# Moving the relation-type term of the second graph layer out of its closing matmul chain into the first pass, with a DRAM round trip per tile

A Trainium2 kernel in raw Bass, reviewed for correctness before it was run.

## The reference

~~~python
import numpy as np
import jax
import jax.numpy as jnp
def _softmax(x, axis=-1):
    return jax.nn.softmax(x, axis=axis)
def _gelu(x):
    return jax.nn.gelu(x, approximate=True)
def _silu(x):
    return jax.nn.silu(x)
def _sigmoid(x):
    return jax.nn.sigmoid(x)
def _layernorm(x, axis=-1, eps=1e-05):
    m = jnp.mean(x, axis=axis, keepdims=True)
    v = jnp.var(x, axis=axis, keepdims=True)
    return (x - m) / jnp.sqrt(v + eps)
def _scatter_add(tgt, idx, src, axis=0):
    return tgt.at[idx].add(src)
def _segment_sum(src, seg, n):
    return jax.ops.segment_sum(src, seg, n)
kernel_name = 'mk_gnn_resnorm_d2_gnn_r8_638852'
def setup_inputs(seed: int=0):
    np.random.seed(seed)
    _w = jnp.asarray
    def _rec_inputs():
        import jax
        import jax.numpy as jnp
        _gk = jax.random.key(seed)
        x = -0.000202 + 1 * jax.random.normal(jax.random.fold_in(_gk, 1), (6250, 128), jnp.float32)
        src = jax.random.randint(jax.random.fold_in(_gk, 2), (200000,), 0, 6250, jnp.int32)
        dst = jax.random.randint(jax.random.fold_in(_gk, 3), (200000,), 0, 6250, jnp.int32)
        _o = jnp.argsort(dst, stable=True)
        src = src[_o]
        dst = dst[_o]
        edge_type_200 = jax.random.randint(jax.random.fold_in(_gk, 13), (200000,), 0, 200, jnp.int32)
        return (x, src, dst, edge_type_200)
    x, src, dst, edge_type_200 = _rec_inputs()
    def _L0_gnn_setup():
        import jax, jax.numpy as jnp
        import numpy as np
        N, E, D, R = (6250, 100000, 128, 200)
        key = jax.random.key(seed)
        ks = jax.random.split(key, 8)
        h = jax.random.normal(ks[0], (N, D), jnp.float32)
        emb_rel = jax.random.normal(ks[1], (R, D), jnp.float32)
        loop_weight = jax.random.normal(ks[2], (D, D), jnp.float32) * 0.05
        attn_fc_w = jax.random.normal(ks[3], (D, 3 * D), jnp.float32) * 0.05
        attn_fc2_w = jax.random.normal(ks[4], (1, D), jnp.float32) * 0.05
        src = jax.random.randint(ks[5], (E,), 0, N)
        dst = jax.random.randint(ks[6], (E,), 0, N)
        etype = jax.random.randint(ks[7], (E,), 0, R)
        return {'h': h, 'emb_rel': emb_rel, 'loop_weight': loop_weight, 'attn_fc_w': attn_fc_w, 'attn_fc2_w': attn_fc2_w, 'src': src, 'dst': dst, 'etype': etype}
    _L0_gnn_all = _L0_gnn_setup()
    _L0_gnn_in = {k: v for k, v in _L0_gnn_all.items() if k in ('emb_rel', 'loop_weight', 'attn_fc_w', 'attn_fc2_w')}
    del _L0_gnn_all
    def _L1_gnn_setup():
        import jax, jax.numpy as jnp
        import numpy as np
        N_NODES = 12500
        N_EDGES = 80000
        N_RELS = 200
        D = 128
        RRELU_SLOPE = (1.0 / 8.0 + 1.0 / 3.0) / 2.0
        def rrelu(x):
            return jnp.where(x >= 0, x, x * RRELU_SLOPE)
        def _layer(h, e_h, src, dst, iso_mask, norm, W_r, W_sl, W_el):
            self_msg = jnp.where(iso_mask[:, None], h @ W_el, h @ W_sl)
            msg = (e_h + h[src]) @ W_r
            agg = jax.ops.segment_sum(msg, dst, num_segments=h.shape[0])
            return rrelu(agg * norm + self_msg)
        key = jax.random.key(seed)
        ks = jax.random.split(key, 12)
        inp = {'ent_embed': jax.random.normal(ks[0], (N_NODES, D), dtype=jnp.float32), 'rel_embed': jax.random.normal(ks[1], (N_RELS, D), dtype=jnp.float32), 'norm': jax.random.uniform(ks[2], (N_NODES, 1), dtype=jnp.float32), 'src': jax.random.randint(ks[3], (N_EDGES,), 0, N_NODES), 'dst': jax.random.randint(ks[4], (N_EDGES,), 0, N_NODES), 'rel_id': jax.random.randint(ks[5], (N_EDGES,), 0, N_RELS)}
        scale = 1.0 / np.sqrt(D)
        for i, name in enumerate(['W_r1', 'W_sl1', 'W_el1', 'W_r2', 'W_sl2', 'W_el2']):
            inp[name] = jax.random.uniform(ks[6 + i], (D, D), dtype=jnp.float32, minval=-scale, maxval=scale)
        return inp
    _L1_gnn_all = _L1_gnn_setup()
    _L1_gnn_in = {k: v for k, v in _L1_gnn_all.items() if k in ('rel_embed', 'W_r1', 'W_sl1', 'W_el1', 'W_r2', 'W_sl2', 'W_el2')}
    del _L1_gnn_all
    return {'x': x, 'src': src, 'dst': dst, 'edge_type_200': edge_type_200, 'L0_gnn_emb_rel': _L0_gnn_in['emb_rel'], 'L0_gnn_loop_weight': _L0_gnn_in['loop_weight'], 'L0_gnn_attn_fc_w': _L0_gnn_in['attn_fc_w'], 'L0_gnn_attn_fc2_w': _L0_gnn_in['attn_fc2_w'], 'L1_gnn_rel_embed': _L1_gnn_in['rel_embed'], 'L1_gnn_W_r1': _L1_gnn_in['W_r1'], 'L1_gnn_W_sl1': _L1_gnn_in['W_sl1'], 'L1_gnn_W_el1': _L1_gnn_in['W_el1'], 'L1_gnn_W_r2': _L1_gnn_in['W_r2'], 'L1_gnn_W_sl2': _L1_gnn_in['W_sl2'], 'L1_gnn_W_el2': _L1_gnn_in['W_el2']}
def reference(x, src, dst, edge_type_200, L0_gnn_emb_rel, L0_gnn_loop_weight, L0_gnn_attn_fc_w, L0_gnn_attn_fc2_w, L1_gnn_rel_embed, L1_gnn_W_r1, L1_gnn_W_sl1, L1_gnn_W_el1, L1_gnn_W_r2, L1_gnn_W_sl2, L1_gnn_W_el2):
    import jax
    import jax.numpy as jnp
    def _L0_gnn_ref(h, emb_rel, loop_weight, attn_fc_w, attn_fc2_w, src, dst, etype):
        import jax, jax.numpy as jnp
        import numpy as np
        N, E, D, R = (6250, 100000, 128, 200)
        num_nodes = h.shape[0]
        Ws, Wd, Wr = jnp.split(attn_fc_w, 3, axis=1)
        hs = h[src]
        a = hs @ Ws.T + h[dst] @ Wd.T + emb_rel[etype] @ Wr.T
        e = jax.nn.leaky_relu((a @ attn_fc2_w.T)[:, 0], 0.01)
        m = jax.ops.segment_max(e, dst, num_segments=num_nodes)
        w = jnp.exp(e - m[dst])
        denom = jax.ops.segment_sum(w, dst, num_segments=num_nodes)
        alpha = w / denom[dst]
        agg = jax.ops.segment_sum(alpha[:, None] * hs, dst, num_segments=num_nodes)
        deg = jax.ops.segment_sum(jnp.ones_like(e), dst, num_segments=num_nodes)
        agg = jnp.where(deg[:, None] > 0, agg, h)
        return agg + h @ loop_weight
    def _L1_gnn_ref(ent_embed, rel_embed, norm, src, dst, rel_id, W_r1, W_sl1, W_el1, W_r2, W_sl2, W_el2):
        import jax, jax.numpy as jnp
        import numpy as np
        N_NODES = 12500
        N_EDGES = 80000
        N_RELS = 200
        D = 128
        RRELU_SLOPE = (1.0 / 8.0 + 1.0 / 3.0) / 2.0
        def rrelu(x):
            return jnp.where(x >= 0, x, x * RRELU_SLOPE)
        def _layer(h, e_h, src, dst, iso_mask, norm, W_r, W_sl, W_el):
            self_msg = jnp.where(iso_mask[:, None], h @ W_el, h @ W_sl)
            msg = (e_h + h[src]) @ W_r
            agg = jax.ops.segment_sum(msg, dst, num_segments=h.shape[0])
            return rrelu(agg * norm + self_msg)
        num_nodes = ent_embed.shape[0]
        e_h = rel_embed[rel_id]
        in_deg = jax.ops.segment_sum(jnp.ones_like(dst), dst, num_segments=num_nodes)
        iso_mask = in_deg == 0
        h = ent_embed
        for W_r, W_sl, W_el in [(W_r1, W_sl1, W_el1), (W_r2, W_sl2, W_el2)]:
            h = _layer(h, e_h, src, dst, iso_mask, norm, W_r, W_sl, W_el)
        return h
    deg = jnp.maximum(jax.ops.segment_sum(jnp.ones(dst.shape, jnp.float32), dst, num_segments=6250), 1.0)
    deg_isqrt = deg ** (-0.5)
    x = _layernorm(x + _L0_gnn_ref(x, L0_gnn_emb_rel, L0_gnn_loop_weight, L0_gnn_attn_fc_w, L0_gnn_attn_fc2_w, src, dst, edge_type_200), axis=-1)
    x = _layernorm(x + _L1_gnn_ref(x, L1_gnn_rel_embed, deg_isqrt[:, None], src, dst, edge_type_200, L1_gnn_W_r1, L1_gnn_W_sl1, L1_gnn_W_el1, L1_gnn_W_r2, L1_gnn_W_sl2, L1_gnn_W_el2), axis=-1)
    return x
_drawn_inputs = setup_inputs
def setup_inputs(seed=0):
    import zlib
    import numpy as np
    out = dict(_drawn_inputs(seed))
    spreads = {}
    factors = {}
    for name, (base, spread) in spreads.items():
        noise = np.random.default_rng([zlib.crc32(name.encode()), seed]).standard_normal(out[name].shape)
        drawn = base * np.exp(spread * noise) if base else spread * noise
        out[name] = jnp.asarray(drawn.astype(out[name].dtype))
    for name, factor in factors.items():
        out[name] = (out[name] * factor).astype(out[name].dtype)
    return out
~~~

## The kernel before

This version passed the check below.

Parts that the change does not touch are left out, as marked.

~~~python
from contextlib import ExitStack, contextmanager
import concourse.bass as bass
from concourse import mybir
F32 = mybir.dt.float32
BF16 = mybir.dt.bfloat16
I32 = mybir.dt.int32
I16 = mybir.dt.int16
ALU = mybir.AluOpType
ACT = mybir.ActivationFunctionType
AX = mybir.AxisListType.X
P = 128
N, D, R, E = 6250, 128, 200, 200000
R2 = R - P
TN = 125
NT = N // TN
PAIRS = NT // 2
C = 33
HC = C // 2
WIN = C * P
GRAN = 32
EP = 125
EW = E // EP
NS = EW // GRAN
HW = 132
CUTS = ((0, 112), (112, EP))
G = 5
KG = N // G
TG = TN // G
GC = 2
GW = GC * P // GRAN
GB = 128
NGB = -(-KG // GB)
KGP = NGB * GB
HI = NT
CW = G * HI
GROUPS = (4, 4, 4, 4, 3, 3, 3)
JB = max(GROUPS)
BT = len(GROUPS)
GROUP_AT = [sum(GROUPS[:j_]) for j_ in range(BT)]
BCH = JB * GC
HGR = 32
NHG = KGP // HGR
HNODES = HGR * G
XP = 25
NXP = NT // XP
QB = 4
QK = 4
QW = WIN // (QB * QK)
RING = 12
BIG = 1e30
SHIFT = 128.0
NBK = 2
RD = 4
HS = HI + 2
HH = HS // 2
ND3 = 3 * D
SLOPE = (1.0 / 8.0 + 1.0 / 3.0) / 2.0
EPS = 1e-5
NBMAX = -(-E // WIN)
PADW = -(-(NBMAX * WIN) // P) - E // P + 1
PAD = P * PADW
NODST = 16383.0
GRP = 4
NG = -(-C // GRP)
TGRP = 8
NTG = -(-C // TGRP)
L0_LINKS = 37
SLEN = 20
EARLY, DONE_TO = {}, [t_ + 1 for t_ in range(NT)]
for t_ in range(12, NT - 2):
    room = min(SLEN, (HI - 1 - t_) * ND3 // TN - 3)
    r_ = max(range(2, 34), key=lambda r: (min(room, t_ - DONE_TO[r]), -r))
    n_ = min(room, t_ - DONE_TO[r_])
    if n_ >= 5:
        EARLY[t_] = (r_, DONE_TO[r_], DONE_TO[r_] + n_)
        DONE_TO[r_] += n_
EARLY_TILES = sorted(EARLY)
PIECES = []
for t_ in range(NT - 1):
    for h_ in range(DONE_TO[t_], HI, HH):
        PIECES.append((0, t_, h_, min(h_ + HH, HI)))
LOWER = len(PIECES)
for t_ in range(NT):
    PIECES += [(1, t_, 0, HH), (1, t_, HH, HS)]
PIECES_TO = []
for m_, (k_, t_, h_, e_) in enumerate(PIECES):
    if e_ == (HI if k_ == 0 else HS):
        PIECES_TO.append(m_ + 1)
assert EP * EW == E and NS * GRAN == EW and NT * TN == N and KG * G == N and TG * G == TN and sum(GROUPS) == TG and JB <= 4
assert QB * QK * QW == WIN and QW % C == 0 and CW <= 256 and NXP * XP == NT and NBMAX * WIN <= E + PAD
SEQ = {}
for k_ in range(QK):
    SEQ["dr", 0, k_] = len(SEQ)
SEQ["types", 0] = len(SEQ)
SEQ["turned", 0] = len(SEQ)
for t_ in range(NT):
    if t_ + 1 < NT:
        for k_ in range(QK):
            SEQ["dr", t_ + 1, k_] = len(SEQ)
    if t_ == 0:
        SEQ["types", 1] = len(SEQ)
        SEQ["turned", 1] = len(SEQ)
# ... lines 103 to 130 left out
def build(nc, x, src, dst, etype, emb_rel, loop_w, fc_w, fc2_w, rel_emb, W_r, W_sl, W_el, out):
    ctx = ExitStack()
    with ctx:
        def sb(name, shape, dt=F32):
            return ctx.enter_context(nc.sbuf_tensor(name, shape, dt))
        def sem(name):
            return ctx.enter_context(nc.semaphore(name))
        def dram(name, shape, dt):
            return nc.dram_tensor(name, shape, dt, kind="Internal").ap()
        d16, e16 = dram("dst16", (E,), I16), dram("etype16", (E,), I16)
        rec = dram("edge_records", (E // GRAN + 6, 2 * GRAN), F32)
        starts = dram("group_starts", (KGP + 8,), F32)
        drs = dram("edge_terms", (2, 3, WIN), F32)
        counts = dram("counts", (NT, P, HS * TN), BF16)
        x1d = dram("dense_input", (N, D), F32)
        rows0 = dram("rows0", (N, HW), F32)
        srcp, dstp, etp = (dram(n, (E + PAD,), I32) for n in ("src_padded", "dst_padded", "etype_padded"))
        table = [dram("rows_general", (N, HW), F32), dram("rows1", (N, D), F32), dram("rows2", (N, D), F32)]
        AW = 46464
        arena = sb("arena", [P, AW])
        at_ = [0]
        def here(word):
            at_[0] = word
        def carve(shape, dt=F32):
            n = 1
            for d_ in shape[1:]:
                n *= d_
            size = n
            n = n if dt in (F32, I32) else -(-n // 2)
            v_ = arena[:, at_[0]:at_[0] + n]
            at_[0] += n
            assert at_[0] <= AW, at_[0]
# ... lines 163 to 170 left out
        ROWS_AT = at_[0]
        rows = carve([P, 2, C, HW])
        hot = carve([P, RING, P])
        HOTB_AT = at_[0]
        hotb = carve([P, C, P], BF16)
        TOH_AT = at_[0]
        toh = carve([P, C, R], BF16)
        LIST_AT = at_[0]
        dB = carve([P, WIN], I16)
        eB = carve([P, WIN], I16)
        tohT0 = carve([P, WIN], BF16)
        drow = carve([P, QK, QW])
        AT_AT = at_[0]
        AT = carve([P, HI, TN], BF16)
        OHM_AT = at_[0]
        ohm = carve([P, 2, BCH, CW], BF16)
        ohl = carve([P, 2, BCH, P], BF16)
        ctb = carve([P, 2, 2, TN], BF16)
        yr = carve([P, 2, D])
        hotT, tohT1 = dB.bitcast(BF16), eB.bitcast(BF16)
        here(0)
        xs = carve([P, NT, HW])
        dall = carve([P, EW], I32)
        wfc = carve([P, ND3])
        embr = carve([P, 2, D])
        relr = carve([P, 2, D])
        relT = carve([P, R])
        assert at_[0] <= 9600
        here(9600)
        smp = carve([P, 4, NS])
        pf = carve([P, HGR + 2])
        tst = carve([P, 4, NT + 2])
# ... lines 203 to 205 left out
        IDX_AT = 16000 - 2 * KGP
        SRC_AT = at_[0]
        srcl = carve([P, EW], I32)
        REC_AT = at_[0]
# ... lines 210 to 237 left out
        thr_i = carve([P, NT + 1], I32)
        pcol_i = carve([P, 1], I32)
        kcol_i = carve([P, NGB], I32)
        here(OHM_AT)
        ohh = carve([P, NS, NHG], BF16)
        olt = carve([P, NS, HGR + 2], BF16)
        here(ROWS_AT)
        hs1 = carve([P, NT, ND3], BF16)
        hs = [hs0, hs1]
        here(HOTB_AT)
        h1r = carve([P, 4, D])
        yo = carve([P, 4, D])
        here(LIST_AT)
        ring = carve([P, RD, HH, TN], BF16)
        assert at_[0] <= AT_AT
        mv = sb("mv", [P, NT, 2])
        rstd = sb("rstd", [P, NT])
        degs = sb("degs", [P, NT])
        norm = sb("norm", [P, NT])
        iso = sb("iso", [P, NT])
        niso = sb("niso", [P, NT])
        srcw = sb("srcw", [P, 2, C], I32)
        dstw = sb("dstw", [P, 2, C], I32)
        etw = sb("etw", [P, 2, C], I32)
        xt = sb("xt", [P, 3, D])
# ... lines 263 to 269 left out
        FS = sb("FS", [P, C])
        LS = sb("LS", [P, C])
# ... lines 272 to 277 left out
        M = sb("M", [P, C])
# ... lines 279 to 283 left out
        XY = sb("XY", [1, 2, P])
# ... lines 285 to 320 left out
        bank01 = [ctx.enter_context(nc.psum_tensor(f"bank{i}", [P, 512], F32)) for i in range(2)]
        pair = [ctx.enter_context(nc.psum_tensor(f"pair{i}", [P, 1024], F32)) for i in range(NBK)]
        bank67 = [ctx.enter_context(nc.psum_tensor(f"bank{i}", [P, 512], F32)) for i in (6, 7)]
# ... lines 324 to 329 left out
        S = {}
# ... lines 331 to 334 left out
        def s(name):
            if name not in S:
                S[name] = s(spare.pop()) if name.startswith("g_") else sem(name)
            return S[name]
        def seq(*key):
            return SEQ[key]
        def early_counts(n):
# ... lines 342 to 390 left out
        ROWS_STORED = 16 * 2 * NXP
        def sp_fast(sp):
# ... lines 393 to 401 left out
            def load_wide(t, first):
                if t >= 1:
                    sp.wait_ge(s("pb"), seq("dr", t - 1, QK - 1) + 1)
                for a, w in ((d16, dB), (e16, eB)):
                    sp.dma_start(w[:], a[bass.ds(first, WIN)].partition_broadcast(P)).then_inc(s("ld_wide"), 16)
            def reshape_terms(t):
                sp.wait_ge(s("ev"), seq("dr", t, QK - 1) + 1)
                for b in range(QB):
                    sp.dma_start(drs[t % 2, :, b * QK * QW:(b + 1) * QK * QW], drow[GRAN * b:GRAN * b + 3].rearrange("p k w -> p (k w)"))\
# ... lines 411 to 415 left out
            def store_counts(t):
                sp.wait_ge(s("ev"), seq("cnt", t, BT - 1) + 1)
                sp.dma_start(counts[t][:, 0:HI * TN], AT[:, :, :].rearrange("p h d -> p (h d)")).then_inc(s("at_stored"), 16)
                sp.wait_ge(s("ev"), seq("turned", t) + 1)
                sp.dma_start(counts[t][:, HI * TN:HS * TN], ctb[:, t % 2, :, :].rearrange("p h d -> p (h d)")).then_inc(s("at_stored"), 16)
            def store_x1(t):
                sp.wait_ge(s("x1_ready"), t + 1)
                sp.dma_start(x1d[t * TN:(t + 1) * TN], yr[0:TN, t % 2, :]).then_inc(s("x1_stored"), 16)
            def load_early(t):
                r, h0, h1 = EARLY[t]
                e = EARLY_TILES.index(t)
                if e >= 1:
                    sp.wait_ge(s("pb"), seq("early", EARLY_TILES[e - 1]) + 1)
                sp.wait_ge(s("at_stored"), 32 * (r + 1))
                sp.dma_start(early_counts(h1 - h0).rearrange("p h d -> p (h d)"), counts[r][:, h0 * TN:h1 * TN]).then_inc(s("ld_early"), 16)
# ... lines 431 to 448 left out
            for t in range(NT):
                if t + 2 < NT:
                    f2 = load_lists(t + 2)
                    load_wide(t + 2, f2)
                if t in EARLY:
                    load_early(t)
                if t + 1 < NT:
                    reshape_terms(t + 1)
                else:
                    for m in range(RD):
                        load_piece(m)
                if t < NT - 1:
                    store_x1(t)
                store_counts(t)
            store_x1(NT - 1)
            for m in range(RD, len(PIECES)):
                load_piece(m)
        def pool_shared(pool):
            pool.iota(iota_i[:], [[1, 256]], base=0, channel_multiplier=0).then_inc(s("iotas"), 1)
            pool.iota(thr_i[:], [[TN, NT + 1]], base=0, channel_multiplier=0).then_inc(s("iotas"), 1)
            pool.iota(kcol_i[:], [[CW * GB, NGB]], base=0, channel_multiplier=CW).then_inc(s("iotas"), 1)
            pool.iota(pcol_i[:], [[0, 1]], base=0, channel_multiplier=1).then_inc(s("iotas"), 1)
            pool.memset(ident[:], 0.0).then_inc(s("pool_c"), 1)
            pool.memset(tri[:], 0.0).then_inc(s("pool_c"), 1)
            pool.wait_ge(s("pool_c"), 1)
# ... lines 474 to 483 left out
        def pool_fast(pool):
            pool.wait_ge(s("st_rows"), ROWS_STORED)
            for t in range(1, NT):
                q = t % 2
                pool.wait_ge(s("ld_w%d" % q), 48 * (t // 2 + 1) - (0 if q else 16))
                if t == 2:
                    pool.wait_ge(s("st_rec"), 48)
# ... lines 491 to 514 left out
                act.activation(xs[0:EP, k * XP:(k + 1) * XP, 0:D], xin[0:EP, k * XP:(k + 1) * XP, :], ACT.Copy).then_inc(s("xs_copied"), 1)
            act.wait_ge(s("ld_et"), 32)
            act.activation(e16s[0:EP], etl[0:EP], ACT.Copy, bias=SHIFT).then_inc(s("e16_ready"), 1)
        def act_evac(act, n, o, i):
            act.wait_ge(s("pb"), n + 1)
            act.activation(o, i, ACT.Copy).then_inc(s("ev"), 1)
        def act_fast(act):
            def terms(t):
                if t >= 1:
                    act.wait_ge(s("dr_stored"), 16 * QB * t)
                for k in range(QK):
                    n = seq("dr", t, k)
                    act_evac(act, n, drow[0:99, k, :], slot(n)[0:99, 0:QW])
            def types_in(t):
                n = seq("types", t)
                act_evac(act, n, ctd[0:TN, :], slot(n)[0:TN, 0:R])
            def types(t):
                n = seq("turned", t)
                b_ = slot(n)
                act.wait_ge(s("pb"), n + 1)
                if t >= 2:
                    act.wait_ge(s("at_stored"), 32 * (t - 1))
                    act.wait_ge(s("pd0"), t - 1)
                act.activation(ctb[:, t % 2, 0, :], b_[:, 0:TN], ACT.Copy)
                act.activation(ctb[0:R2, t % 2, 1, :], b_[0:R2, P:P + TN], ACT.Copy).then_inc(s("ev"), 1)
            def batch(t, j):
                if j == 0 and t >= 1:
                    act.wait_ge(s("at_stored"), 32 * t)
                    act.wait_ge(s("pd0"), t)
# ... lines 544 to 547 left out
                else:
                    two, one = groups_of(n, w)
                    act.wait_ge(s("pb"), n + 1)
                    act.activation(AT[:, :, d0:d0 + 2 * G], two, ACT.Copy)
                    act.activation(AT[:, :, d0 + 2 * G:d0 + 3 * G], one, ACT.Copy).then_inc(s("ev"), 1)
# ... lines 553 to 564 left out
            def node_a(k, t):
                n = k * NT + t
                b_ = bank[6] if k == 0 else bank[2 + n % 2]
                act.wait_ge(s("nm"), n + 1)
                act.activation(hs[k][0:TN, t, 0:D], b_[0:TN, 2 * D:ND3], ACT.Copy).then_inc(s("h0"), 1)
                if n >= 2:
                    act.wait_ge(s("res_set"), n - 1)
                act.activation(slt[0:TN, n % 2, :], b_[0:TN, D:2 * D], ACT.Copy, scale=niso[0:TN, t:t + 1]).then_inc(s("h0"), 1)
            def node_b(k, t):
                n = k * NT + t
                act.wait_ge(s("r1"), n + 1)
                act.activation(hs[k][0:TN, t, D:2 * D], tmp[0:TN, n % 2, :], ACT.Copy).then_inc(s("h1"), 1)
            def load_x1(t):
                if t >= 3:
                    act.wait_ge(s("x1_used"), t - 2)
                act.dma_start(xt[0:TN, t % 3, :], x1d[t * TN:(t + 1) * TN]).then_inc(s("ld_x1%d" % (t % 3)), 16)
            def store_out(t):
                act.wait_ge(s("o_ready"), t + 1)
                act.dma_start(out[t * TN:(t + 1) * TN], yo[0:TN, t % 4, :]).then_inc(s("out%d" % (t % 4)), 16)
            act.wait_ge(s("relT_ps"), 1)
            act.activation(relT[:], bank[2][:, 0:R], ACT.Copy).then_inc(s("relT_c"), 1)
            self_in(0)
            terms(0)
            types_in(0)
            types(0)
            for t in range(NT):
                if t + 1 < NT:
                    self_in(t + 1)
                if t >= 1:
# ... lines 594 to 621 left out
                elif t < NT - 1:
# ... lines 623 to 632 left out
                    node_a(0, t)
                else:
                    roots(t)
                    node_t(t)
                    node_a(0, t)
            node_b(0, NT - 1)
            node_t(NT)
            for t in range(NT):
                if t + 1 < NT:
                    node_t(NT + t + 1)
                node_a(1, t)
                node_b(1, t)
            act.wait_ge(s("x1_stored"), 16 * NT)
            for t in range(3):
                load_x1(t)
            for t in range(NT):
                act.wait_ge(s("var2"), t + 1)
                act.activation(rstd[0:TN, t:t + 1], mv[0:TN, t, 1:2], ACT.Sqrt, bias=epst[0:TN, 0:1]).then_inc(s("rs2"), 1)
                if t >= 1:
                    store_out(t - 1)
                if t >= 1 and t + 2 < NT:
                    load_x1(t + 2)
            store_out(NT - 1)
            for j in range(4):
                act.wait_ge(s("out%d" % j), 16 * len(range(j, NT, 4)))
        def pe_shared(pe):
# ... lines 659 to 670 left out
        def pe_fast(pe):
            pe.wait_ge(s("consts"), 2)
            pe.wait_ge(s("ld_wgt"), 16 * 8)
            def self_in(t):
                pe.wait_ge(s("ld_xt%d" % (t % 3)), 16 * (t // 3 + 1))
                if t >= 1:
                    pe.wait_ge(s("self_used"), t)
                pe.transpose(bank[1][:, 0:TN], xt[0:TN, t % 3, :], ident[0:TN, 0:TN]).then_inc(s("xT"), 1)
            def self_out(t):
                pe.wait_ge(s("xTc"), t + 1)
                pe.matmul(bank[1][0:TN, P:P + D + 1], nT[:, 0, 0:TN], wlp[:, 0:D + 1], start=True, stop=True).then_inc(s("self_ps"), 1)
            def before(n):
                if n >= NBK:
                    pe.wait_ge(s("ev"), n - NBK + 1)
                return slot(n)
            def terms(t):
                pe.wait_ge(s("hotT_ready"), t + 1)
                for k in range(QK):
                    n = seq("dr", t, k)
                    b_ = before(n)
                    for b in range(QB):
                        o = b_[GRAN * b:GRAN * b + 3, 0:QW]
                        cs = slice((b * QK + k) * QW, (b * QK + k + 1) * QW)
                        pe.matmul(o, Zd[0:TN, t % 2, 0:3], hotT[0:TN, cs], start=True, stop=False)
                        pe.matmul(o, Zr[:, 0, 0:3], tohT0[:, cs], start=False, stop=False)
                        r = pe.matmul(o, Zr[0:R2, 1, 0:3], tohT1[0:R2, cs], start=False, stop=True)
                    r.then_inc(s("pb"), 1)
            def types_in(t):
                n = seq("types", t)
                b_ = before(n)
                pe.wait_ge(s("hot_ready"), t + 1)
                for c in range(C):
                    r = pe.matmul(b_[0:TN, 0:R], hotb[:, c, 0:TN], toh[:, c, :], start=(c == 0), stop=(c == C - 1))
                r.then_inc(s("pb"), 1)
            def types(t):
                n = seq("turned", t)
                b_ = before(n)
                pe.wait_ge(s("ev"), seq("types", t) + 1)
                pe.matmul(b_[:, 0:TN], ctd[0:TN, 0:P], identb[0:TN, 0:TN], start=True, stop=True)
                pe.matmul(b_[0:R2, P:P + TN], ctd[0:TN, P:R], identb[0:TN, 0:TN], start=True, stop=True).then_inc(s("pb"), 1)
            def degree(t):
                pe.wait_ge(s("ev"), seq("turned", t) + 1)
                o = sums[0:TN, D + 2:D + 3]
                pe.matmul(o, ctb[:, t % 2, 0, :], onesb[:, 0:1], start=True, stop=False)
                pe.matmul(o, ctb[0:R2, t % 2, 1, :], onesb[0:R2, 0:1], start=False, stop=True)
            def batch(t, j):
# ... lines 717 to 720 left out
                for gi in range(GROUPS[j]):
                    for c in range(GC):
                        r = pe.matmul(group_of(n, gi), ohl[:, sl, gi * GC + c, :], ohm[:, sl, gi * GC + c, :],
                                      start=(c == 0), stop=(c == GC - 1))
                r.then_inc(s("pb"), 1)
            def early(t):
                r_, h0, h1 = EARLY[t]
# ... lines 728 to 732 left out
                for h in range(h0, h1):
                    r = pe.matmul(b_[0:TN, 0:ND3], held[0:TN, h - h0, :], hs0[0:TN, h, :], start=(h == h0), stop=(h == h1 - 1))
                r.then_inc(s("pb"), 1)
            def x1_in(t):
                pe.wait_ge(s("x1_ready"), t + 1)
# ... lines 738 to 743 left out
            def row(t):
                pe.wait_ge(s("ev"), seq("cnt", t, BT - 1) + 1)
                pe.wait_ge(s("h0"), 2 * t + 2)
                pe.wait_ge(s("hs_ready"), t + 1)
# ... lines 748 to 750 left out
                pe.matmul(o, ctb[:, t % 2, 0, :], relW[:, 0, 0, :], start=False, stop=False)
                pe.matmul(o, ctb[0:R2, t % 2, 1, :], relW[0:R2, 0, 1, :], start=False, stop=True).then_inc(s("pd0"), 1)
            pe.transpose(bank[2][:, 0:P], relr[:, 0, :], ident[:])
            pe.transpose(bank[2][:, P:R], relr[0:R2, 1, :], ident[0:R2, 0:R2]).then_inc(s("relT_ps"), 1)
            self_in(0)
            self_out(0)
            pe.wait_ge(s("relT_c"), 1)
            for k in range(2):
                pe.matmul(bank[4 + k][:, 0:D], relT[:, 0:P], wall[:, k, 2 * D:ND3], start=True, stop=True)
                pe.matmul(bank[4 + k][0:R2, D:2 * D], relT[:, P:R], wall[:, k, 2 * D:ND3], start=True, stop=True).then_inc(s("relW_ps"), 1)
            pe.wait_ge(s("relW_used"), 1)
            terms(0)
            types_in(0)
            types(0)
            for t in range(NT):
# ... lines 766 to 793 left out
                if t == 0:
                    types_in(1)
                    types(1)
                    for b in range(NGB):
# ... lines 798 to 800 left out
                        for m in range(2 * GC):
                            r = pe.transpose(b_[:, m * P:(m + 1) * P], recc[:, b % 2, m // GC, (m % GC) * P:(m % GC + 1) * P], ident[:])
                        r.then_inc(s("pb"), 1)
                    for j in range(BT):
                        batch(0, j)
# ... lines 806 to 826 left out
            def node_m(t):
                n = NT + t
                pe.wait_ge(s("hTc"), n + 1)
                if t >= 2:
                    pe.wait_ge(s("r1"), n - 1)
                    pe.wait_ge(s("h0"), 2 * (n - 1))
                pe.matmul(bank[2 + n % 2][0:TN, 0:ND3], nT[:, n % 2, 0:TN], wall[:, 1, :], start=True, stop=True).then_inc(s("nm"), 1)
            AMID = {2: (node_t, NT - 3), 3: (node_m, NT - 4), 6: (node_t, NT - 2), 7: (node_m, NT - 3),
                    10: (node_t, NT - 1), 11: (node_m, NT - 2), 15: (node_m, NT - 1)}
            for m, (k, t, h0, h1) in enumerate(PIECES):
                job = t if k == 0 else NT - 1 + t
                first = DONE_TO[t] if k == 0 else 0
                last = HI if k == 0 else HS
                o = bank[4 + job % 2][0:TN, 0:ND3]
                if h0 == first and job >= 2:
                    pe.wait_ge(s("sum_read"), job - 1)
                pe.wait_ge(s("ring%d" % (m % RD)), 16 * (m // RD + 1))
                for h in range(h0, h1):
                    if k == 0 and t == 0:
                        if h == 26:
                            x1_in(NT - 1)
                        if h == 34:
                            x1_node(NT - 1)
                        if h == NT - 1:
                            pe.wait_ge(s("hs_ready"), NT)
                    if k == 1 and t == 0:
                        if h in AMID:
                            step, tile = AMID[h]
# ... lines 855 to 870 left out
        def dve_shared(v, link):
# ... lines 872 to 925 left out
            def scores(k):
# ... lines 927 to 930 left out
                link(v.tensor_tensor(prod[0:EP], xin[0:EP, ts, :], vb[0:EP, None, 0:D].broadcast_to([EP, XP, D]), ALU.mult))
                v.tensor_reduce(xs[0:EP, ts, D], prod[0:EP], AX, ALU.add).then_inc(s("s_ready"), 1)
            v.wait_ge(s("base_ps"), 1)
            v.wait_ge(s("pf_ready"), 1)
# ... lines 935 to 959 left out
        def dve_fast(v, link):
# ... lines 961 to 1013 left out
            def prepare_edges(t):
                q = t % 2
                v.wait_ge(s("ld_w%d" % q), 48 * (t // 2 + 1) - (0 if q else 16))
                v.tensor_scalar(dl2[:], dstw[:, q, :][:, :, None].broadcast_to([P, C, 2]), thr[:, t:t + 1], None, ALU.subtract)
                v.tensor_copy(et2[:], etw[:, q, :][:, :, None].broadcast_to([P, C, 2]))
                link(v.tensor_scalar(dstB[:], dstw[:, q, :], -BIG, None, ALU.mult))
                if t >= 1:
                    v.wait_ge(s("wm"), C * t)
                    v.wait_ge(s("pb"), seq("types", t - 1) + 1)
                paired(hotb, dl2, C)
                paired(toh, et2, C).then_inc(s("hot_ready"), 1)
# ... lines 1025 to 1027 left out
            def terms(t):
                v.wait_ge(s("ld_dr"), 16 * (t + 1))
                link(v.tensor_tensor(dr[:], drw[:, 0, :], drw[:, 1, :], ALU.add))
                v.tensor_tensor(dr[:], dr[:], drw[:, 2, :], ALU.add).then_inc(s("dr_summed"), 1)
            def weights(t):
                q = t % 2
# ... lines 1034 to 1036 left out
                else:
                    v.wait_ge(s("gath%d" % q), 16 * C * (t // 2 + q))
                v.tensor_tensor(u[:], rows[:, q, :, D], dr[:], ALU.add).then_inc(s("u_done"), 1)
                v.wait_ge(s("u_done"), t + 1)
                link(v.tensor_tensor_scan(lf[:], Kx[:, 0:C], u[:], 0.0, ALU.add, ALU.max))
# ... lines 1042 to 1078 left out
            def node_in(k, t):
                n = k * NT + t
                b_ = bank[6] if k == 0 else bank[2 + n % 2]
                v.wait_ge(s("nm"), n + 1)
                v.wait_ge(s("h0"), 2 * n + 2)
                v.scalar_tensor_tensor(acc[0:TN, t, :], b_[0:TN, 0:D], iso[0:TN, t:t + 1], slt[0:TN, n % 2, :], ALU.mult, ALU.add)\
                    .then_inc(s("res_set"), 1)
                if n >= 2:
                    v.wait_ge(s("hs_ready"), n - 1)
                v.tensor_tensor(tmp[0:TN, n % 2, :], b_[0:TN, 2 * D:ND3], hs[k][0:TN, t, 0:D], ALU.subtract).then_inc(s("r1"), 1)
            def node_out(k, t):
                n = k * NT + t
                v.wait_ge(s("h1"), n + 1)
                v.tensor_tensor(hs[k][0:TN, t, 2 * D:ND3], tmp[0:TN, n % 2, :], hs[k][0:TN, t, D:2 * D], ALU.subtract)\
                    .then_inc(s("hs_ready"), 1)
            def row_sum(t):
                v.wait_ge(s("pd0"), t + 1)
                v.wait_ge(s("res_set"), t + 1)
                a, n_ = acc[0:TN, t, :], norm[0:TN, t:t + 1]
                link(v.scalar_tensor_tensor(a, bank[6][0:TN, 0:D], n_, a, ALU.mult, ALU.add))
                link(v.scalar_tensor_tensor(a, bank[6][0:TN, D:2 * D], n_, a, ALU.mult, ALU.add))
                v.scalar_tensor_tensor(a, bank[6][0:TN, 2 * D:ND3], n_, a, ALU.mult, ALU.add).then_inc(s("row_read"), 1)
            def early_sum(t):
                r_ = EARLY[t][0]
                b_ = slot(seq("early", t))
                v.wait_ge(s("pb"), seq("early", t) + 1)
                a, n_ = acc[0:TN, r_, :], norm[0:TN, r_:r_ + 1]
                link(v.scalar_tensor_tensor(a, b_[0:TN, 0:D], n_, a, ALU.mult, ALU.add))
                link(v.scalar_tensor_tensor(a, b_[0:TN, D:2 * D], n_, a, ALU.mult, ALU.add))
                v.scalar_tensor_tensor(a, b_[0:TN, 2 * D:ND3], n_, a, ALU.mult, ALU.add).then_inc(s("early_read"), 1)
            def batch(t, j):
# ... lines 1110 to 1115 left out
                if n >= 2:
                    v.wait_ge(s("pb"), seq("cnt", (n - 2) // BT, (n - 2) % BT) + 1)
                c0, n_ = GROUP_AT[j] * GC * 2, GROUPS[j] * GC
                for kind, o in ((0, ohm), (1, ohl)):
# ... lines 1120 to 1143 left out
            for t in range(NT):
# ... lines 1145 to 1147 left out
                    node_out(0, t - 1)
                    for j in range(2):
                        batch(t, j)
                    row_sum(t - 1)
                    for j in range(2, BT):
                        batch(t, j)
                weights(t)
                if t - 1 in EARLY:
                    early_sum(t - 1)
                if more:
                    prepare_wide(t + 1)
                if t == 0:
                    finalize(0)
                    prepare_edges(1)
                    for b in range(NGB):
                        v.wait_ge(s("ld_rec%d" % b), 16)
                        if b >= 2:
                            v.wait_ge(s("pb"), seq("idx", b - 2) + 1)
                        for m in range(2):
                            w = recw[:, b, :, m * GRAN:(m + 1) * GRAN]
                            o = recc[:, b % 2, m, :].rearrange("p (j r) -> p j r", r=GRAN)
                            r = v.tensor_scalar(o, w, kcol[:, b:b + 1], None, ALU.subtract) if m == 0 else v.tensor_copy(o, w)
                        r.then_inc(s("recc_ready"), 1)
                    v.wait_ge(s("ev"), seq("idx", NGB - 1) + 1)
                    for j in range(BT):
                        batch(0, j)
                    normalise(0)
                elif more:
                    for j in range(2):
                        batch(t, j)
                    prepare_edges(t + 1)
                    batch(t, 2)
                    finalize(t)
                    batch(t, 3)
                    normalise(t)
                    batch(t, 4)
                    row_sum(t - 1)
                    for j in range(5, BT):
                        batch(t, j)
                else:
                    finalize(t)
                    normalise(t)
                if more:
# ... lines 1191 to 1215 left out
                    node_in(1, t - 3)
                    node_out(1, t - 3)
            def normalised(t):
                yt = yo[0:TN, t % 4, :]
                v.wait_ge(s("rs2"), t + 1)
                link(v.reciprocal(rstd[0:TN, t:t + 1], rstd[0:TN, t:t + 1]))
                v.tensor_scalar(yt, yt, mv[0:TN, t, 0:1], rstd[0:TN, t:t + 1], ALU.subtract, ALU.mult).then_inc(s("o_ready"), 1)
            for t in range(NT):
                o, yt = h1r[0:TN, t % 4, :], yo[0:TN, t % 4, :]
                if t == 0:
                    v.wait_ge(s("hT"), 2 * NT)
                layer_sum(NT - 1 + t, t, o)
                link(v.scalar_tensor_tensor(o, o, SLOPE, o, ALU.mult, ALU.max))
                v.wait_ge(s("ld_x1%d" % (t % 3)), 16 * (t // 3 + 1))
                if t >= 4:
                    v.wait_ge(s("out%d" % (t % 4)), 16 * (t // 4))
                v.tensor_tensor(yt, xt[0:TN, t % 3, :], o, ALU.add).then_inc(s("x1_used"), 1)
                v.wait_ge(s("x1_used"), t + 1)
                link(v.bn_stats(stat[0:TN, :], yt))
                link(v.bn_aggr(mv[0:TN, t, :], stat[0:TN, :]))
                v.nop().then_inc(s("var2"), 1)
                if t >= 1:
                    normalised(t - 1)
            normalised(NT - 1)
        here(0)
# ... lines 1241 to 1273 left out
        g_mrun = carve([P, NT])
        def g_tile(t_, i):
            return t_[:, bass.ds(i, 1), :].rearrange("p a f -> p (a f)")
        def sp_general(sp):
            sp.wait_ge(s("g_start"), 1)
            sp.dma_start(g_wfc[:], fc_w).then_inc(s("g_ld"), 16)
            sp.dma_start(g_emb[0:P, 0, :], emb_rel[0:P]).then_inc(s("g_ld"), 16)
            sp.dma_start(g_emb[0:R2, 1, :], emb_rel[P:R]).then_inc(s("g_ld"), 16)
            sp.dma_start(g_rel[0:P, 0, :], rel_emb[0:P]).then_inc(s("g_ld"), 16)
            sp.dma_start(g_rel[0:R2, 1, :], rel_emb[P:R]).then_inc(s("g_ld"), 16)
            sp.dma_start(g_wloop[:, 0:D], loop_w).then_inc(s("g_ld"), 16)
            sp.dma_start(g_xs[0:TN, :, 0:D], x.rearrange("(t p) f -> p t f", p=TN)).then_inc(s("g_ld"), 16)
# ... lines 1286 to 1329 left out
        def act_general(act):
# ... lines 1331 to 1335 left out
            with act.Fori(0, NT) as i:
                act.wait_ge(s("g_ct"), 1)
                act.sem_clear(s("g_ct"))
                act.activation(g_cT[:, 0, :], bank[5][:, 0:P], ACT.Copy)
                act.activation(g_cT[0:R2, 1, :], bank[5][0:R2, P:2 * P], ACT.Copy).then_inc(s("g_ctc"), 1)
                act.wait_ge(s("g_er"), 1)
                act.sem_clear(s("g_er"))
# ... lines 1343 to 1362 left out
            act.activation(rstd[0:TN], mv[0:TN, :, 1], ACT.Sqrt, bias=epst[0:TN, 0:1]).then_inc(s("rs"), 1)
            act.activation(norm[0:TN], degs[0:TN], ACT.Sqrt).then_inc(s("rs"), 1)
            nodes(1)
            nodes(2)
            act.wait_ge(s("g_var"), 3)
            act.activation(rstd[0:TN], mv[0:TN, :, 1], ACT.Sqrt, bias=epst[0:TN, 0:1]).then_inc(s("rs"), 1)
        def pe_general(pe):
# ... lines 1370 to 1374 left out
            pe.transpose(bank[5][:, 0:P], g_emb[:, 0, :], ident[:])
            pe.transpose(bank[5][:, P:R], g_emb[0:R2, 1, :], ident[0:R2, 0:R2]).then_inc(s("g_v3"), 1)
            pe.wait_ge(s("g_vr"), 1)
            pe.matmul(bank[6][:, 0:R], g_vrb[:], g_embT[:], start=True, stop=True).then_inc(s("g_v3"), 1)
# ... lines 1379 to 1389 left out
            with pe.Fori(0, NT) as i:
# ... lines 1391 to 1398 left out
                pe.transpose(bank[5][:, 0:P], g_cacc[:, 0:P], ident[:])
                pe.transpose(bank[5][0:R2, P:2 * P], g_cacc[:, P:R], ident[:]).then_inc(s("g_ct"), 1)
                pe.wait_ge(s("g_ctc"), 1)
                pe.sem_clear(s("g_ctc"))
                pe.matmul(bank[5][:, 2 * P:3 * P], g_rel[:, 0, :], g_cT[:, 0, :], start=True, stop=False)
                pe.matmul(bank[5][:, 2 * P:3 * P], g_rel[0:R2, 1, :], g_cT[0:R2, 1, :], start=False, stop=True).then_inc(s("g_er"), 1)
            with pe.Fori(0, NBMAX) as b:
                pe.wait_ge(s("g_up"), 1)
# ... lines 1407 to 1450 left out
        def dve_general(v):
# ... lines 1452 to 1495 left out
            v.wait_ge(s("g_nd"), NT)
            v.tensor_reduce(g_small[:, 0:1], g_ssd[:, :, 0], AX, ALU.min).then_inc(s("g_low"), 1)
            v.tensor_reduce(g_small[0:1, 3:4], g_rrow[0:1, :], AX, ALU.min)
            v.wait_ge(s("g_low_ps"), 1)
# ... lines 1500 to 1616 left out
            def layer_norm(k):
                v.wait_ge(s("rs"), 2 if k == 0 else 3)
                if k == 0:
                    v.reciprocal(norm[0:TN], norm[0:TN])
                link(v.reciprocal(rstd[0:TN], rstd[0:TN]))
                turn_over()
                with v.Fori(0, NT) as i:
                    one = bass.ds(i, 1)
                    a = g_acc[0:TN, one, 0:D].rearrange("p a f -> p (a f)")
                    v.tensor_scalar(a, a, mv[0:TN, one, 0:1].rearrange("p a f -> p (a f)"), rstd[0:TN, one],
                                    ALU.subtract, ALU.mult).then_inc(s("g_ns1") if k == 0 else s("g_fin"), 1)
            layer_norm(0)
            v.wait_ge(s("g_ns1"), NT)
# ... lines 1630 to 1741 left out
_INS = ['x', 'src', 'dst', 'edge_type_200', 'L0_gnn_emb_rel', 'L0_gnn_loop_weight', 'L0_gnn_attn_fc_w', 'L0_gnn_attn_fc2_w',
        'L1_gnn_rel_embed', 'L1_gnn_W_r1', 'L1_gnn_W_sl1', 'L1_gnn_W_el1', 'L1_gnn_W_r2', 'L1_gnn_W_sl2', 'L1_gnn_W_el2']
def kernel(**inputs):
# ... lines 1745 to 1750 left out
    for name in _INS:
        v = _np.ascontiguousarray(inputs[name])
        arrays[f"in_{name}_dram"] = v
        a[name] = nc.dram_tensor(f"in_{name}_dram", v.shape, _mybir.dt.from_np(v.dtype), kind="ExternalInput").ap()
    out = nc.dram_tensor("out_0_dram", (N, D), F32, kind="ExternalOutput").ap()
# ... lines 1756 to 1762 left out
~~~

## The change

In the second layer, each destination tile's matmul chain ended with two extra blocks that multiply the relation-type counts by the projected relation embeddings. That product depends only on data available in the first pass. It is now computed there, in the unused second bank of the PSUM slot that holds the last edge-term chunk. VectorE folds the three bf16 parts into one fp32 tile, which goes to DRAM and returns beside the dense input in the final loop. All tiles but the last then skip two blocks of loads and matmuls in the closing phase.

~~~diff
--- before.py
+++ after.py
@@ -79,13 +79,14 @@
 for t_ in range(NT - 1):
     for h_ in range(DONE_TO[t_], HI, HH):
         PIECES.append((0, t_, h_, min(h_ + HH, HI)))
 LOWER = len(PIECES)
+LAST = [HI] * (NT - 1) + [HS]
 for t_ in range(NT):
-    PIECES += [(1, t_, 0, HH), (1, t_, HH, HS)]
+    PIECES += [(1, t_, 0, HH), (1, t_, HH, LAST[t_])]
 PIECES_TO = []
 for m_, (k_, t_, h_, e_) in enumerate(PIECES):
-    if e_ == (HI if k_ == 0 else HS):
+    if e_ == (HI if k_ == 0 else LAST[t_]):
         PIECES_TO.append(m_ + 1)
 assert EP * EW == E and NS * GRAN == EW and NT * TN == N and KG * G == N and TG * G == TN and sum(GROUPS) == TG and JB <= 4
 assert QB * QK * QW == WIN and QW % C == 0 and CW <= 256 and NXP * XP == NT and NBMAX * WIN <= E + PAD
 SEQ = {}
@@ -142,8 +143,9 @@
         starts = dram("group_starts", (KGP + 8,), F32)
         drs = dram("edge_terms", (2, 3, WIN), F32)
         counts = dram("counts", (NT, P, HS * TN), BF16)
         x1d = dram("dense_input", (N, D), F32)
+        typed_d = dram("type_terms", (N, D), F32)
         rows0 = dram("rows0", (N, HW), F32)
         srcp, dstp, etp = (dram(n, (E + PAD,), I32) for n in ("src_padded", "dst_padded", "etype_padded"))
         table = [dram("rows_general", (N, HW), F32), dram("rows1", (N, D), F32), dram("rows2", (N, D), F32)]
         AW = 46464
@@ -186,8 +188,9 @@
         ohm = carve([P, 2, BCH, CW], BF16)
         ohl = carve([P, 2, BCH, P], BF16)
         ctb = carve([P, 2, 2, TN], BF16)
         yr = carve([P, 2, D])
+        typed = carve([P, 2, D])
         hotT, tohT1 = dB.bitcast(BF16), eB.bitcast(BF16)
         here(0)
         xs = carve([P, NT, HW])
         dall = carve([P, EW], I32)
@@ -246,8 +249,10 @@
         hs = [hs0, hs1]
         here(HOTB_AT)
         h1r = carve([P, 4, D])
         yo = carve([P, 4, D])
+        typed_in = carve([P, 3, D])
+        assert at_[0] <= TOH_AT
         here(LIST_AT)
         ring = carve([P, RD, HH, TN], BF16)
         assert at_[0] <= AT_AT
         mv = sb("mv", [P, NT, 2])
@@ -457,8 +462,10 @@
                 else:
                     for m in range(RD):
                         load_piece(m)
                 if t < NT - 1:
+                    sp.wait_ge(s("typed_ready"), t + 1)
+                    sp.dma_start(typed_d[t * TN:(t + 1) * TN], typed[0:TN, t % 2, :]).then_inc(s("typed_stored"), 16)
                     store_x1(t)
                 store_counts(t)
             store_x1(NT - 1)
             for m in range(RD, len(PIECES)):
@@ -523,8 +530,10 @@
                 if t >= 1:
                     act.wait_ge(s("dr_stored"), 16 * QB * t)
                 for k in range(QK):
                     n = seq("dr", t, k)
+                    if t >= 1 and k == QK - 1:
+                        act.wait_ge(s("typed_ready"), t)
                     act_evac(act, n, drow[0:99, k, :], slot(n)[0:99, 0:QW])
             def types_in(t):
                 n = seq("types", t)
                 act_evac(act, n, ctd[0:TN, :], slot(n)[0:TN, 0:R])
@@ -577,8 +586,10 @@
             def load_x1(t):
                 if t >= 3:
                     act.wait_ge(s("x1_used"), t - 2)
                 act.dma_start(xt[0:TN, t % 3, :], x1d[t * TN:(t + 1) * TN]).then_inc(s("ld_x1%d" % (t % 3)), 16)
+                if t < NT - 1:
+                    act.dma_start(typed_in[0:TN, t % 3, :], typed_d[t * TN:(t + 1) * TN]).then_inc(s("ld_typed%d" % (t % 3)), 16)
             def store_out(t):
                 act.wait_ge(s("o_ready"), t + 1)
                 act.dma_start(out[t * TN:(t + 1) * TN], yo[0:TN, t % 4, :]).then_inc(s("out%d" % (t % 4)), 16)
             act.wait_ge(s("relT_ps"), 1)
@@ -642,8 +653,9 @@
                     node_t(NT + t + 1)
                 node_a(1, t)
                 node_b(1, t)
             act.wait_ge(s("x1_stored"), 16 * NT)
+            act.wait_ge(s("typed_stored"), 16 * (NT - 1))
             for t in range(3):
                 load_x1(t)
             for t in range(NT):
                 act.wait_ge(s("var2"), t + 1)
@@ -682,13 +694,19 @@
             def before(n):
                 if n >= NBK:
                     pe.wait_ge(s("ev"), n - NBK + 1)
                 return slot(n)
+            def type_term(t, n):
+                o = bank[3 + 2 * (n % NBK)][0:TN, 0:ND3]
+                pe.matmul(o, ctb[:, t % 2, 0, :], relW[:, 1, 0, :], start=True, stop=False)
+                pe.matmul(o, ctb[0:R2, t % 2, 1, :], relW[0:R2, 1, 1, :], start=False, stop=True)
             def terms(t):
                 pe.wait_ge(s("hotT_ready"), t + 1)
                 for k in range(QK):
                     n = seq("dr", t, k)
                     b_ = before(n)
+                    if t >= 1 and k == QK - 1:
+                        type_term(t - 1, n)
                     for b in range(QB):
                         o = b_[GRAN * b:GRAN * b + 3, 0:QW]
                         cs = slice((b * QK + k) * QW, (b * QK + k + 1) * QW)
                         pe.matmul(o, Zd[0:TN, t % 2, 0:3], hotT[0:TN, cs], start=True, stop=False)
@@ -835,9 +853,9 @@
                     10: (node_t, NT - 1), 11: (node_m, NT - 2), 15: (node_m, NT - 1)}
             for m, (k, t, h0, h1) in enumerate(PIECES):
                 job = t if k == 0 else NT - 1 + t
                 first = DONE_TO[t] if k == 0 else 0
-                last = HI if k == 0 else HS
+                last = HI if k == 0 else LAST[t]
                 o = bank[4 + job % 2][0:TN, 0:ND3]
                 if h0 == first and job >= 2:
                     pe.wait_ge(s("sum_read"), job - 1)
                 pe.wait_ge(s("ring%d" % (m % RD)), 16 * (m // RD + 1))
@@ -1090,8 +1108,15 @@
                 n = k * NT + t
                 v.wait_ge(s("h1"), n + 1)
                 v.tensor_tensor(hs[k][0:TN, t, 2 * D:ND3], tmp[0:TN, n % 2, :], hs[k][0:TN, t, D:2 * D], ALU.subtract)\
                     .then_inc(s("hs_ready"), 1)
+            def type_sum(t):
+                n = seq("dr", t + 1, QK - 1)
+                v.wait_ge(s("pb"), n + 1)
+                if t >= 2:
+                    v.wait_ge(s("typed_stored"), 16 * (t - 1))
+                v.tensor_reduce(typed[0:TN, t % 2, :], bank[3 + 2 * (n % NBK)][0:TN, 0:ND3].rearrange("p (k f) -> p f k", k=3), AX, ALU.add)\
+                    .then_inc(s("typed_ready"), 1)
             def row_sum(t):
                 v.wait_ge(s("pd0"), t + 1)
                 v.wait_ge(s("res_set"), t + 1)
                 a, n_ = acc[0:TN, t, :], norm[0:TN, t:t + 1]
@@ -1156,8 +1181,9 @@
                     early_sum(t - 1)
                 if more:
                     prepare_wide(t + 1)
                 if t == 0:
+                    type_sum(0)
                     finalize(0)
                     prepare_edges(1)
                     for b in range(NGB):
                         v.wait_ge(s("ld_rec%d" % b), 16)
@@ -1174,8 +1200,9 @@
                     normalise(0)
                 elif more:
                     for j in range(2):
                         batch(t, j)
+                    type_sum(t)
                     prepare_edges(t + 1)
                     batch(t, 2)
                     finalize(t)
                     batch(t, 3)
@@ -1224,8 +1251,11 @@
                 o, yt = h1r[0:TN, t % 4, :], yo[0:TN, t % 4, :]
                 if t == 0:
                     v.wait_ge(s("hT"), 2 * NT)
                 layer_sum(NT - 1 + t, t, o)
+                if t < NT - 1:
+                    v.wait_ge(s("ld_typed%d" % (t % 3)), 16 * (t // 3 + 1))
+                    link(v.scalar_tensor_tensor(o, typed_in[0:TN, t % 3, :], norm[0:TN, t:t + 1], o, ALU.mult, ALU.add))
                 link(v.scalar_tensor_tensor(o, o, SLOPE, o, ALU.mult, ALU.max))
                 v.wait_ge(s("ld_x1%d" % (t % 3)), 16 * (t // 3 + 1))
                 if t >= 4:
                     v.wait_ge(s("out%d" % (t % 4)), 16 * (t // 4))
~~~

## The check

The check is the build for the chip, then a run in the instruction-level simulator with its race detector on. The run must end, and the outputs must be finite and agree with the reference within bounds. The ways it can end:

A. it passes
B. a data race: two accesses to the same memory (SBUF, PSUM or DRAM) that nothing orders, a PSUM bank conflict among them
C. a semaphore race: a wait that different increments can meet, or an increment or clear that is not ordered with a wait and can change what the wait sees
D. deadlock or hang: instructions wait on each other for ever, whether the build finds the cycle, the simulator stops, or the run times out
E. NaN or inf turns up in an output or on the way
F. wrong values: finite, but they differ from the reference by more than the check allows
G. a read of memory that was never written or still holds another tile's data, or an access out of bounds
H. the build refuses the kernel: no space, an operand or instruction that the hardware rules do not allow, or a check of the builder such as low-precision accumulation
I. the chip stops the program with an error

## The review, before the run

**PSUM bank.** `type_term(t-1, n)` writes `bank[3 + 2 * (n % NBK)]`, columns 0:384. The edge terms of slot `n` use columns 0:264 (`QW` = 4224/16) of the pair's first bank. The accumulation groups are therefore in different banks, and `start=True` in one cannot clear the other.
- Before the write, `before(n)` waits for the evacuation of `n-2`.
- DVE reads after `pb >= n+1`.
- ACT waits `typed_ready >= t` before the evacuation that raises `ev` for `n`, so PE cannot reuse the pair before DVE has read it.
- The ACT read of the first bank and the DVE read of the second are in different banks.

**ctb.** `type_term(t-1)` needs `types(t-1)` finished. For t=1, n is 9 and PE has waited `ev >= 8`, while "turned",0 is number 5. Slot `(t-1)%2` is rewritten by `types(t+1)`, which waits for `pb` of "turned",t+1. That number comes after "dr",t,3, so the read is over.

**Deadlock.** ACT now waits for DVE at "dr",t+1,3, and DVE in `type_sum(t)` waits for PE at the same number.
- PE needs `hotT_ready`, from `prepare_wide(t+1)`, which precedes `type_sum(t)` on DVE. It also needs evacuations only up to "dr",t+1,1.
- The two batches ahead of `type_sum(t)` wait on cnt(t-1,5) and cnt(t-1,6), which are earlier numbers.
- At t=0 `type_sum(0)` precedes `finalize(0)`, and nothing visible in `terms(1)` needs that result.
- SP reaches its `typed_ready` wait after `reshape_terms(t+1)`, when it is already met.

**Counts.** `type_sum` runs for t=0..48, giving 49 increments. SP stores 49 tiles, and ACT waits `16 * (NT - 1)`. `ld_typed0` gets 17 loads (0,3,…,48), and the last wait is 16*17. Tile 49 keeps `LAST` = 52 and its type blocks, and both its load and its add are skipped.

**Pieces.** `PIECES`, `PIECES_TO` and `last` all use `LAST[t]`. The piece count is unchanged, so the ring semaphores still match. The `AMID` keys are at most 15.

**SBUF.** `typed_in` occupies words 1024..1408 of a 2112-word region, and its assertion holds. Its old contents (`hotb`) are finished before `x1_stored` reaches 16*NT. Slot reuse is guarded by `x1_used`, raised after the read of `typed_in`. `typed` adds 256 words; if `rows` starts at 16000, it ends near 45963, below 46464. An overlay in hidden lines is possible but unlikely.

**Values.** `relW[:, 1]` holds three bf16 parts, and the rearranged reduce adds them in fp32. The term is multiplied by `norm` and added before the leaky step, as the chain did. The relu already read `o` directly after `layer_sum`, so that helper must already order its last write. The new op is itself linked.

**Least trusted place.** `v.wait_ge(s("typed_stored"), 16 * (t - 1))` guards slot `t%2`. At `type_sum(2)` it waits for 16, while store 1 may already have been issued, because SP needs only `typed_ready >= 2`. No wait puts store 1 after the completion of store 0, as far as the visible lines show.

The Trainium skill's DMA page says that two DMAs in flight on one semaphore can satisfy such a wait together. Elsewhere the kernel mostly gives each slot its own semaphore (`ring%d`, `out%d`, `ld_x1%d`), or waits for everything issued. A strict detector could reject this line.

Against that, `x1_stored` is also one semaphore over a two-slot buffer, stored beside it, and that version passed, although its guard is hidden. The two typed stores are also a whole tile apart in time. `16 * t`, or one semaphore per parity, would remove the doubt.

Chances: A 0.56, B 0.05, C 0.25, D 0.05, E 0.01, F 0.03, G 0.01, H 0.03, I 0.01.

Forecast: A

## The result

The version failed with a semaphore race.

~~~text
SemaphoreRace: DVE (I-34235) waits for semaphore $133 typed_stored >= 16, which can be met by SP (I-178) (incremented it to 16) and also by SP (I-215) (incremented it to 32): on hardware the wait may pass after either.
~~~

## The repair

A later version passed the same check. Against the failing version:

~~~diff
--- before.py
+++ after.py
@@ -458,19 +458,19 @@
                 if t in EARLY:
                     load_early(t)
                 if t + 1 < NT:
                     reshape_terms(t + 1)
                 else:
                     for m in range(RD):
                         load_piece(m)
                 if t < NT - 1:
                     sp.wait_ge(s("typed_ready"), t + 1)
-                    sp.dma_start(typed_d[t * TN:(t + 1) * TN], typed[0:TN, t % 2, :]).then_inc(s("typed_stored"), 16)
+                    sp.dma_start(typed_d[t * TN:(t + 1) * TN], typed[0:TN, t % 2, :]).then_inc(s("typed_stored%d" % (t % 2)), 16)
                     store_x1(t)
                 store_counts(t)
             store_x1(NT - 1)
             for m in range(RD, len(PIECES)):
                 load_piece(m)
         def pool_shared(pool):
             pool.iota(iota_i[:], [[1, 256]], base=0, channel_multiplier=0).then_inc(s("iotas"), 1)
             pool.iota(thr_i[:], [[TN, NT + 1]], base=0, channel_multiplier=0).then_inc(s("iotas"), 1)
             pool.iota(kcol_i[:], [[CW * GB, NGB]], base=0, channel_multiplier=CW).then_inc(s("iotas"), 1)
@@ -648,19 +648,20 @@
                     node_a(0, t)
             node_b(0, NT - 1)
             node_t(NT)
             for t in range(NT):
                 if t + 1 < NT:
                     node_t(NT + t + 1)
                 node_a(1, t)
                 node_b(1, t)
             act.wait_ge(s("x1_stored"), 16 * NT)
-            act.wait_ge(s("typed_stored"), 16 * (NT - 1))
+            for j in range(2):
+                act.wait_ge(s("typed_stored%d" % j), 16 * len(range(j, NT - 1, 2)))
             for t in range(3):
                 load_x1(t)
             for t in range(NT):
                 act.wait_ge(s("var2"), t + 1)
                 act.activation(rstd[0:TN, t:t + 1], mv[0:TN, t, 1:2], ACT.Sqrt, bias=epst[0:TN, 0:1]).then_inc(s("rs2"), 1)
                 if t >= 1:
                     store_out(t - 1)
                 if t >= 1 and t + 2 < NT:
                     load_x1(t + 2)
@@ -1107,19 +1108,19 @@
             def node_out(k, t):
                 n = k * NT + t
                 v.wait_ge(s("h1"), n + 1)
                 v.tensor_tensor(hs[k][0:TN, t, 2 * D:ND3], tmp[0:TN, n % 2, :], hs[k][0:TN, t, D:2 * D], ALU.subtract)\
                     .then_inc(s("hs_ready"), 1)
             def type_sum(t):
                 n = seq("dr", t + 1, QK - 1)
                 v.wait_ge(s("pb"), n + 1)
                 if t >= 2:
-                    v.wait_ge(s("typed_stored"), 16 * (t - 1))
+                    v.wait_ge(s("typed_stored%d" % (t % 2)), 16 * (t // 2))
                 v.tensor_reduce(typed[0:TN, t % 2, :], bank[3 + 2 * (n % NBK)][0:TN, 0:ND3].rearrange("p (k f) -> p f k", k=3), AX, ALU.add)\
                     .then_inc(s("typed_ready"), 1)
             def row_sum(t):
                 v.wait_ge(s("pd0"), t + 1)
                 v.wait_ge(s("res_set"), t + 1)
                 a, n_ = acc[0:TN, t, :], norm[0:TN, t:t + 1]
                 link(v.scalar_tensor_tensor(a, bank[6][0:TN, 0:D], n_, a, ALU.mult, ALU.add))
                 link(v.scalar_tensor_tensor(a, bank[6][0:TN, D:2 * D], n_, a, ALU.mult, ALU.add))
                 v.scalar_tensor_tensor(a, bank[6][0:TN, 2 * D:ND3], n_, a, ALU.mult, ALU.add).then_inc(s("row_read"), 1)
~~~

## Which parts matter

Each of these was run through the same check:

- only the part of the repair at lines 467 to 467 (from `sp.dma_start(typed_d[t * TN:(t + 1) * TN], typed[0:TN, t % 2, :]).then`) of the failing version: deadlocked ("DeadlockException: Deadlock detected! / simulate(): machine quiescent with 25 timeline(s) still parked — deadlock: /   core 0 I-15792: parked on DeviceAcquire { device: Engine { engine: PE, component: WAIT_STAGE }, role: OTHER, parts: DeviceParts { mask: 65535, mode: 0 } }")
- only the part of the repair at lines 657 to 657 (from `act.wait_ge(s("typed_stored"), 16 * (NT - 1))`) of the failing version: failed with a semaphore race, as before
- only the part of the repair at lines 1116 to 1116 (from `v.wait_ge(s("typed_stored"), 16 * (t - 1))`) of the failing version: deadlocked ("DeadlockException: Deadlock detected! / simulate(): machine quiescent with 25 timeline(s) still parked — deadlock: /   core 0 I-15792: parked on DeviceAcquire { device: Engine { engine: PE, component: WAIT_STAGE }, role: OTHER, parts: DeviceParts { mask: 65535, mode: 0 } }")
- the repair without its part at lines 467 to 467 (from `sp.dma_start(typed_d[t * TN:(t + 1) * TN], typed[0:TN, t % 2, :]).then`) of the failing version: deadlocked ("DeadlockException: Deadlock detected! / simulate(): machine quiescent with 25 timeline(s) still parked — deadlock: /   core 0 I-15793: parked on DeviceAcquire { device: Engine { engine: PE, component: WAIT_STAGE }, role: OTHER, parts: DeviceParts { mask: 65535, mode: 0 } }")
- the repair without its part at lines 657 to 657 (from `act.wait_ge(s("typed_stored"), 16 * (NT - 1))`) of the failing version: deadlocked ("DeadlockException: Deadlock detected! / simulate(): machine quiescent with 7 timeline(s) still parked — deadlock: /   core 0 I-14429: parked on SemWait { wait: SyncWait { sync_type: semaphore, id: 193, ant_name: Some("typed_stored"), wait_mode: sem_ge_imm, wait_value: Some(784), wait_reg: None }, receive_overhead_ns: 4 }")
- the repair without its part at lines 1116 to 1116 (from `v.wait_ge(s("typed_stored"), 16 * (t - 1))`) of the failing version: deadlocked ("DeadlockException: Deadlock detected! / simulate(): machine quiescent with 25 timeline(s) still parked — deadlock: /   core 0 I-15793: parked on DeviceAcquire { device: Engine { engine: PE, component: WAIT_STAGE }, role: OTHER, parts: DeviceParts { mask: 65535, mode: 0 } }")

## Why

The fault is the pair of the store and the wait that guards its buffer. SP issues the store with `.then_inc(s("typed_stored"), 16)`, one semaphore for both slots of `typed`. DVE, before it overwrites slot `t % 2`, waits with `v.wait_ge(s("typed_stored"), 16 * (t - 1))`.

**Arithmetic.** The wait is skipped for t = 0 and 1. At t = 2 its value is 16, and no other trip has that value, so the message's wait is the one in `type_sum(2)`. That call is about to overwrite slot 0, which the store of tile 0 reads.

SP issues the store of tile 1 once `typed_ready >= 2`, which `type_sum(1)` raises. `type_sum(1)` stands before `type_sum(2)` on DVE, so the store of tile 1 may be issued before DVE reaches the wait. SP has no wait on `typed_stored` between the two stores.

Both stores add 16 to one semaphore. The first two increments bring it to 16 and 32, as the message says, and either leaves the wait satisfied. The wait does not say that store 0 has finished. At t = 3 the value is 32 and stores 1 and 2 stand in the same relation, and so on. The tool names only the first case.

**Contrast in the same kernel.** `at_stored` also covers two slots of `ctb` with a lagging wait, `32 * (t - 1)`. But ACT also waits `at_stored >= 32 * t` before the first count batch of tile t, and `store_counts(t)` waits for that tile's last count evacuation. So a tile's count stores are issued only after those of all earlier tiles have completed. No wait on `typed_stored` did this for the typed stores.

**The repair.** The store now increments `typed_stored%d` by parity, and DVE waits for `16 * (t // 2)` on its own slot's semaphore.
- At t = 2 that is 16 on semaphore 0. The next store that could raise semaphore 0 is tile 2's. It needs `typed_ready >= 3`, which `type_sum(2)` raises after its wait. Only store 0 can meet the wait.
- At t = 48 the value is 16 × 24, and tiles 0, 2, …, 46 are 24 stores.

This cures the wait, because it now counts only stores from the slot about to be overwritten. The ACT line follows the rename: 16 × 25 on semaphore 0 and 16 × 24 on semaphore 1, together the 49 stores.

**Runs of parts.** The three lines work only together.
- The ACT line (657) alone leaves the race as before.
- The store line (467) alone, and the repair without line 1116, leave DVE waiting in `type_sum(2)` on `typed_stored`, which nothing increments any more.
- Line 1116 alone, and the repair without line 467, leave DVE in `type_sum(2)` waiting on `typed_stored0`, which nothing increments.
- The repair without line 657 parks a wait for `typed_stored` at 784 = 16 × 49, the ACT wait before the final loads.

These deadlocks come from a half-done rename. None is a cycle in the original code: in each, the waiter has no incrementer anywhere. In the DVE cases the tool prints a parked PE instruction, which fits PE being held up behind DVE. Which PE instruction it is, the output does not settle.

A one-line alternative, `16 * t` on the old semaphore, would wait for every store issued so far, at the cost of also waiting for the neighbouring slot (not run). No run shows whether the data were actually damaged.

## On a chip

In this kernel it likely does no harm on a chip: before `type_sum(2)` DVE waits in `prepare_wide` for the `x1_stored` count of stores that SP issues behind the typed stores, on the same queue. The Trainium skill's page "DMA: Bandwidth & Descriptors" says that two DMAs in flight on one semaphore can satisfy a wait meant for the first, observed on trn2; by its rule a 125-partition store from SP uses 5 engines, so each store adds 11 at once, and two stores in flight together can reach 22 before any data has landed. `type_sum(2)` could overwrite slot 0 while tile 0 is still being read only if store 0 were still unfinished when store 1 is issued about a tile later; no chip run is shown.

## The review in hindsight

The review named the line, the trip, the numbers and the cure, but forecast A, with C at 0.25. For the increments of `typed_stored`, its own sentence settled the matter: "No wait puts store 1 after the completion of store 0."

The step that went wrong is the counterweight: "Against that, `x1_stored` is also one semaphore over a two-slot buffer, stored beside it, and that version passed, although its guard is hidden." A guard whose value cannot be seen is no evidence, since it may wait for every store issued so far.

The second counterweight, "The two typed stores are also a whole tile apart in time", treats distance in time as ordering. A checker of orderings asks whether some chain of waits separates the two increments, not how far apart they run.

The visible code offered a better comparison. `act.wait_ge(s("at_stored"), 32 * t)` in ACT's `batch` and `act.wait_ge(s("dr_stored"), 16 * QB * t)` both wait for all stores of the earlier tiles before the next can be issued. The visible `typed_stored` waits in `type_sum` ask for one store fewer than may already have been issued, and no wait on `typed_stored` holds that one back until the others have completed. Placing `typed_stored` beside these would have shown it to be the exception.

## What to carry to other kernels

When a change adds a double-buffered DMA, list for each buffer-reuse wait every increment that may already have been issued when the wait runs. If more may have been issued than the wait's value counts, and nothing holds the later ones back until the counted ones have completed, different completions can meet it. One remedy is a semaphore per slot, checked again in the same way. Distance in time, or a similar semaphore whose guard has not been read, does not close the question. When splitting a semaphore, change the increment and every wait together, since each of the six partial renames that were run failed: five in a deadlock, and the ACT line alone with the race as before.
